# Adaptive layer-norm block with gated scan attention and top-2 experts

A Trainium2 kernel in raw Bass, and a series of changes to it. Each change is traced through the code, then its result is given.

The kernel first sweeps over groups of two 128-token tiles as a software pipeline: in step `s` the engines work on groups `s - 2` to `s + 2`, with buffers chosen by parity `r` or `q` and one PSUM bank for each product, except that the logits share `BX` with the transposed `xn`. The sweep normalises, projects, scans with a decay, gates, adds the residual into `x1`, stores `h2` rows to DRAM and computes router logits. After routing, gpsimd gathers token rows for each expert in four chunks, the tensor, scalar and vector engines apply the two layers with weights split into high and low parts, and gpsimd scatters the rows to `y_dram`. A last loop loads the two results for each token, scales and adds them, and stores the output. Every engine runs its own instruction stream, and only counting semaphores order them; `need` skips a constant count of zero or less and issues every run-time count.

## The inputs

The reference program's inputs, by name, type and shape:

~~~text
L0_attn_x: float32 [4, 1024, 256]
L0_attn_Wq: float32 [256, 256]
L0_attn_Wv: float32 [256, 256]
L0_attn_Wo: float32 [256, 256]
L0_attn_Wg: float32 [256, 256]
L0_attn_beta: float32 [16]
L0_attn_ln_gamma: float32 [256]
L0_attn_ln_beta: float32 [256]
L0_ffn_Wg: float32 [256, 8]
L0_ffn_bg: float32 [8]
L0_ffn_W1: float32 [8, 256, 1024]
L0_ffn_b1: float32 [8, 1024]
L0_ffn_W2: float32 [8, 1024, 256]
L0_ffn_b2: float32 [8, 256]
L0_c: float32 [4, 256]
L0_wmod: float32 [256, 1536]
~~~

## The kernel

This version passes the check below. Parts that the changes do not touch are left out, as marked.

~~~python
from contextlib import ExitStack
import concourse.bass as bass
from concourse import mybir
F32 = mybir.dt.float32
F32R = mybir.dt.float32r
BF16 = mybir.dt.bfloat16
I32 = mybir.dt.int32
U32 = mybir.dt.uint32
ALU = mybir.AluOpType
ACT = mybir.ActivationFunctionType
AX_X = mybir.AxisListType.X
P = 128
def adaln_block(nc, x, attn_wT, ln_gamma, ln_beta, beta_ch, router_w, router_b, w1, b1, w2, b2, cT, wmod, out):
    B, S, D = x.shape
    E, _, F = w1.shape
    TOKENS = B * S
    KD = D // P
    KF = F // P
    TILES = TOKENS // P
    TG = 2
    GT = TG * P
    GROUPS = TILES // TG
    GPB = S // GT
    EPS = 1e-5
    TOPK = 2
    CAP = -((-12 * TOKENS * TOPK) // (10 * E))
    ET = -(-CAP // P)
    J = TOPK * TILES
    LAST_COLS = CAP + CAP % 2 - (ET - 1) * P
    CHUNKS = [(0, 2, 2 * P), (7, 3, 2 * P + LAST_COLS), (2, 3, 3 * P), (5, 2, 2 * P)]
    NCH = len(CHUNKS)
    TILES_BEFORE = [sum(n for _, n, _ in CHUNKS[:c]) for c in range(NCH + 1)]
    assert TILES_BEFORE[-1] == ET
    MAXC = [max(CHUNKS[c][2] for c in range(NCH) if c % 2 == r) for r in range(2)]
    NEG = -3.0e38
    x_t = x.rearrange("b (t p) d -> p (b t) d", p=P)
    out_t = out.rearrange("b (t p) d -> p (b t) d", p=P)
    h2_dram = nc.dram_tensor("h2_rows", [TOKENS, D], F32, kind="Internal").ap()
    y_dram = nc.dram_tensor("y_rows", [TOPK * TOKENS, D], F32, kind="Internal").ap()
    mod_dram = nc.dram_tensor("mod_rows", [B, 4 * D], F32, kind="Internal").ap()
# ... lines 41 to 43 left out
    with keep:
        def sem(name):
            return keep.enter_context(nc.semaphore(name))
        def sb(name, shape, dt=F32, stack=keep):
            return stack.enter_context(nc.sbuf_tensor(name, shape, dt))
        psum = keep.enter_context(nc.psum_tensor("psum", [P, 8, 512], F32))
        X = sb("X", [P, TILES, D])
        LG = sb("LG", [P, TILES, E])
        gate1 = sb("gate1", [P, TILES])
        gate2 = sb("gate2", [P, TILES])
        GB = sb("GB", [P, B, D])
        W1raw = sb("W1raw", [P, KD, F])
# ... lines 56 to 60 left out
        sidx = sb("sidx", [P, E, ET], I32)
        early = ExitStack()
        wraw = sb("wraw", [P, 4, KD, D], F32, early)
        wos = sb("wos", [P, KD, D], F32, early)
        wm = sb("wm", [P, KD, 6 * D], F32, early)
        modr = sb("modr", [B, 4, D], F32, early)
        mag = sb("mag", [B, 2, D], F32, early)
        modraw = sb("modraw", [B, 2, D], F32, early)
        sgn = sb("sgn", [B, 2, D], F32, early)
        early.close()
        W1hi = sb("W1hi", [P, KD, F], F32R)
        W1lo = sb("W1lo", [P, KD, F], F32R)
        W2hi = sb("W2hi", [P, KF, D], F32R)
        W2lo = sb("W2lo", [P, KF, D], F32R)
        sa_ = ExitStack()
        zeros = sb("zeros", [P, 256], F32, sa_)
        ct = sb("ct", [P, KD, B], F32, sa_)
        sct = sb("sct", [P, KD, B], F32, sa_)
        lamraw = sb("lamraw", [P, KD], F32, sa_)
        whi = sb("whi", [P, 3, KD, D], F32R, sa_)
        wlo = sb("wlo", [P, 3, KD, D], F32R, sa_)
        wohi = sb("wohi", [P, B, KD, D], F32R, sa_)
        wolo = sb("wolo", [P, B, KD, D], F32R, sa_)
        MB = sb("MB", [P, B, 3, D], F32, sa_)
        modc = sb("modc", [P, 2, KD, B], F32, sa_)
        gcol = sb("gcol", [P, KD], F32, sa_)
        bcol = sb("bcol", [P, KD], F32, sa_)
        go = sb("go", [P, 1], F32, sa_)
        lam = sb("lam", [P, KD], F32, sa_)
        lamt = sb("lamt", [P, KD, GT], F32, sa_)
        neghalf = sb("neghalf", [P, TG], F32, sa_)
        rw = sb("rw", [P, KD, E], F32, sa_)
        rb = sb("rb", [P, E], F32, sa_)
        state = sb("state", [P, KD, 2 * GT + 1], F32, sa_)
        def two(name, shape, dt=F32):
            return [sb(f"{name}{r}", shape, dt, sa_) for r in range(2)]
        st = {n: two(f"st_{n}", [P, TG, 6]) for n in "xyh"}
        mv = {n: two(f"mv_{n}", [P, TG, 2]) for n in "xyh"}
# ... lines 99 to 121 left out
        OH = sb("OH", [P, J, E], BF16, sr)
# ... lines 123 to 148 left out
        NC = E * ET
        JC = 16
# ... lines 151 to 163 left out
        NG = 4
# ... lines 165 to 170 left out
        NT = 4
# ... lines 172 to 177 left out
        s_mod_in = sem("mod_inputs_in")
        s_small = sem("small_inputs_in")
        s_modout = sem("mod_rows_out")
        s_mb = sem("mod_broadcast_in")
        s_w1 = sem("w1_in")
        s_w2 = sem("w2_in")
        s_b2 = sem("b2_in")
        s_zero = sem("y_rows_zeroed")
        s_h2out = [sem(f"h2_out{r}") for r in range(2)]
        s_gat = [sem(f"gathered{c}") for c in range(NCH)]
        s_sca = [sem(f"scattered{c}") for c in range(NCH)]
        s_yin = [sem(f"y_in{r}") for r in range(2)]
        s_out = [sem(f"out{r}") for r in range(2)]
        (s_pc, s_sct, s_modps, s_modcps, s_modrow, s_modc, s_lam, s_lamt, s_whi, s_wlo, s_wo, s_wohi, s_zeros,
         s_w1hi, s_w1lo, s_w2hi, s_w2lo) = (sem(n) for n in (
            "pool_constants", "silu_c", "mod_rows_psum", "mod_cols_psum", "mod_rows", "mod_cols", "decay", "decay_tile",
            "attn_w_hi", "attn_w_lo", "wo_scaled_lo", "wo_hi", "zero_tile", "w1_hi", "w1_lo", "w2_hi", "w2_lo"))
        s_st = {n: sem(f"stats_{n}") for n in "xyh"}
        s_mv = {n: sem(f"meanvar_{n}") for n in "xyh"}
        s_rs = {n: sem(f"rstd_{n}") for n in "xyh"}
        (s_xn, s_xT, s_h32, s_hhi, s_hlo, s_v, s_q, s_g, s_state, s_y, s_gate, s_yT, s_yn, s_ynT, s_z, s_zg, s_zghi,
         s_zglo, s_o, s_x1, s_xn2, s_h2m, s_h2, s_h2T, s_h2Ts, s_lg, s_lgs) = (sem(n) for n in (
            "xn", "xT", "h32", "h_hi", "h_lo", "v_psum", "q_psum", "g_psum", "state", "y", "gate", "yT", "yn", "ynT",
            "z", "zg", "zg_hi", "zg_lo", "o_psum", "x1", "xn2", "h2_scaled", "h2", "h2T_psum", "h2T", "logits_psum",
            "logits"))
        s_go = sem("constants_ready")
        s_tick = sem("waits_held")
        s_modt, s_rc, s_dl, s_ohd, s_cs, s_ybz, s_x1c = (sem(n) for n in (
            "mod_parts", "routing_constants", "logit_delta", "chosen_experts", "tile_sums", "y_tile_cleared", "x1_kept"))
        (s_rv, s_exp, s_cnt, s_oh, s_ohp, s_ohj, s_slots, s_idx) = (sem(n) for n in (
            "routing_steps", "exp_delta", "counts_psum", "onehots", "onehots_p", "onehots_j", "slots_psum", "index_tables"))
        (s_tr, s_thi, s_tlo, s_w1ps, s_gelu, s_ghi, s_glo, s_w2ps, s_yb, s_gcur, s_scur) = (sem(n) for n in (
            "rowsT_psum", "rowsT_hi", "rowsT_lo", "w1_psum", "gelu", "gelu_hi", "gelu_lo", "w2_psum", "y_tile",
            "gather_indices", "scatter_indices"))
        (s_yg, s_ys, s_yw, s_yo) = (sem(n) for n in ("y0_gated", "y_sum", "y_scaled", "out_tile"))
        def need(eng, s, count):
            if not isinstance(count, int) or count > 0:
                eng.wait_ge(s, count)
        def hold(eng):
            eng.sem_inc(s_tick, 1)
        def f32(ap):
            return ap.bitcast(F32)
        def product(eng, dst, terms, done=None):
            n = len(terms)
            for i, (lh, ll, rh, rl) in enumerate(terms):
                eng.matmul(dst, lh, rh, start=(i == 0), stop=False)
                eng.matmul(dst, lh, rl, start=False, stop=False)
                mm = eng.matmul(dst, ll, rh, start=False, stop=(i == n - 1))
            if done is not None:
                mm.then_inc(done, 1)
        def sweep(eng, step):
            for s in range(-2, 4):
                step(s, s % 2)
            with eng.Fori(2, GROUPS // 2 - 1) as i:
                step(2 * i, 0)
                step(2 * i + 1, 1)
            for s in range(GROUPS - 2, GROUPS + 2):
                step(s, s % 2)
        def has(g):
            return not isinstance(g, int) or 0 <= g < GROUPS
        def stats(eng, n, g, r, src):
            hold(eng)
            for t in range(TG):
                eng.bn_stats(st[n][r][:, t, :], src[t]).then_inc(s_st[n], 1)
            eng.wait_ge(s_st[n], TG * g + TG)
            need(eng, s_rs[n], RSN[n] * (g - 1))
            hold(eng)
            for t in range(TG):
                eng.bn_aggr(mv[n][r][:, t, :], st[n][r][:, t, :]).then_inc(s_mv[n], 1)
        RSN = {"x": 4, "y": 4, "h": 3}
        def rstd(eng, n, g, r):
            eng.wait_ge(s_mv[n], TG * g + TG)
            hold(eng)
            eng.tensor_scalar(ve[n][r][:], mv[n][r][:, :, 1], EPS, None, ALU.add).then_inc(s_rs[n], 1)
            eng.tensor_scalar(nm[n][r][:], mv[n][r][:, :, 0], -1.0, None, ALU.mult).then_inc(s_rs[n], 1)
            eng.wait_ge(s_rs[n], RSN[n] * g + 2)
            eng.tensor_tensor(rs[n][r][:], ve[n][r][:], neghalf[:], ALU.pow).then_inc(s_rs[n], 1)
            if n != "h":
                eng.wait_ge(s_rs[n], RSN[n] * g + 3)
                eng.tensor_tensor(nr[n][r][:], nm[n][r][:], rs[n][r][:], ALU.mult).then_inc(s_rs[n], 1)
        BX, BV, BQ, BG, BY, BN, BO, BH = range(8)
        def bank(b):
            return psum[:, b, :].rearrange("p (k n) -> p k n", k=2)
        block = keep.enter_context(nc.Block())
        @block.sync
        def _(sp):
            sp.dma_start(X[:, 0:4, :], x_t[:, 0:4, :]).then_inc(s_x, 16)
            sp.dma_start(wraw[:], attn_wT).then_inc(s_attnw, 16)
            sp.wait_ge(s_modrow, 4)
            sp.dma_start(mod_dram, modr[:].rearrange("b j d -> b (j d)")).then_inc(s_modout, 16)
            sp.wait_ge(s_modout, 16)
            mod_rows = mod_dram.rearrange("b (j d) -> b j d", j=4)
            sp.dma_start(MB[:], mod_rows[:, 0:3, :].partition_broadcast(P)).then_inc(s_mb, 16)
            sp.dma_start(GB[:], mod_rows[:, 3, :].partition_broadcast(P)).then_inc(s_mb, 16)
            with sp.Fori(1, TILES // 4) as i:
                sp.wait_ge(s_x, 16 * i)
                sp.dma_start(X[:, bass.ds(4 * i, 4), :], x_t[:, bass.ds(4 * i, 4), :]).then_inc(s_x, 16)
            sp.wait_ge(s_x, 16 * (TILES // 4))
            sp.wait_ge(s_zeros, 1)
            sp.dma_start(y_dram.rearrange("(p r c) d -> p r (c d)", p=P, c=1),
                         zeros[:].unsqueeze(1).broadcast_to([P, TOPK * TOKENS // P, D])).then_inc(s_zero, 16)
            sp.dma_start(W1raw[:], w1[0].rearrange("(k p) f -> p k f", p=P)).then_inc(s_w1, 16)
            sp.dma_start(W2raw[:], w2[0].rearrange("(k p) d -> p k d", p=P)).then_inc(s_w2, 16)
            sp.dma_start(b2r[:], b2.partition_broadcast(P)).then_inc(s_b2, 16)
            def store_h2(g, r):
                sp.wait_ge(s_h2, TG * (g + 1))
                need(sp, s_h2out[r], 16 * (g // 2))
                sp.dma_start(h2_t[:, bass.ds(TG * g, TG), :], h2[r][:]).then_inc(s_h2out[r], 16)
            store_h2(0, 0)
            store_h2(1, 1)
            with sp.Fori(1, GROUPS // 2) as i:
                store_h2(2 * i, 0)
                store_h2(2 * i + 1, 1)
            with sp.Fori(1, E) as e:
                sp.wait_ge(s_w1hi, KD * e)
                sp.wait_ge(s_w1lo, KD * e)
                sp.dma_start(W1raw[:], w1[e].rearrange("(k p) f -> p k f", p=P)).then_inc(s_w1, 16)
                sp.wait_ge(s_w2hi, KD * e)
                sp.wait_ge(s_w2lo, KD * e)
                sp.dma_start(W2raw[:], w2[e].rearrange("(k p) d -> p k d", p=P)).then_inc(s_w2, 16)
            for c, (_, n, _) in enumerate(CHUNKS):
                sp.wait_ge(s_sca[c], 16 * n * E)
            def load_y(g, r):
                if not isinstance(g, int):
                    sp.wait_ge(s_yg, NT * (g - 1))
                    sp.wait_ge(s_ys, NT * (g - 1))
                sp.dma_start(y0[r][:], y_t[:, bass.ds(NT * g, NT), :]).then_inc(s_yin[r], 16)
                sp.dma_start(y1[r][:], y_t[:, bass.ds(TILES + NT * g, NT), :]).then_inc(s_yin[r], 16)
            load_y(0, 0)
            load_y(1, 1)
            with sp.Fori(1, TILES // NT // 2) as i:
                load_y(2 * i, 0)
                load_y(2 * i + 1, 1)
        @block.gpsimd
        def _(pool):
            pool.memset(zeros[:], 0.0).then_inc(s_zeros, 1)
            pool.memset(ident[:], 0.0).then_inc(s_pc, 1)
            pool.wait_ge(s_pc, 1)
# ... lines 316 to 319 left out
            pool.wait_ge(s_pc, 4)
            pool.memset(go[:], 0.0).then_inc(s_go, 1)
            pool.wait_ge(s_zeros, 1)
            pool.wait_ge(s_lam, 1)
# ... lines 324 to 326 left out
            def scale_wo(b):
# ... lines 328 to 331 left out
                for k in range(KD):
                    pool.tensor_tensor(wos[:, k, :], wraw[:, 3, k, :], MB[:, b, 0, :], ALU.mult).then_inc(s_wo, 1)
                pool.wait_ge(s_wohi, b + 1)
                pool.wait_ge(s_wo, 3 * b + 2)
                pool.tensor_tensor(wolo[:, b], wos[:], f32(wohi[:, b]), ALU.subtract).then_inc(s_wo, 1)
            def split_first(i):
                if i < KD:
# ... lines 339 to 349 left out
            def step(s, r):
                if has(s):
                    need(pool, s_yn, TG * (s - 1))
                    rstd(pool, "y", s, r)
                g, q = s - 1, 1 - r
                if has(g):
                    need(pool, s_h2, TG * (g - 1))
                    rstd(pool, "h", g, q)
                    pool.wait_ge(s_rs["h"], RSN["h"] * g + RSN["h"])
                    hold(pool)
                    for t in range(TG):
                        pool.tensor_scalar(xn2[q][:, t, :], x1[q][:, t, :], nm["h"][q][:, t:t + 1],
                                           rs["h"][q][:, t:t + 1], ALU.add, ALU.mult).then_inc(s_xn2, 1)
                    if isinstance(g, int) and g == 0:
                        pool.wait_ge(s_mb, 16 * 2)
                    b = g // GPB
                    pool.wait_ge(s_xn2, TG * g + TG)
                    for t in range(TG):
                        pool.tensor_tensor(xn2[q][:, t, :], xn2[q][:, t, :], MB[:, b, 2, :], ALU.mult)\
                            .then_inc(s_h2m, 1)
                    need(pool, s_h2T, g - 1)
                    need(pool, s_h2out[q], 16 * (g // 2))
                    pool.wait_ge(s_h2m, TG * g + TG)
                    for t in range(TG):
                        pool.tensor_tensor(h2[q][:, t, :], xn2[q][:, t, :], MB[:, b, 1, :], ALU.add)\
                            .then_inc(s_h2, 1)
                    pool.tensor_copy(X[:, bass.ds(TG * g, TG), :], x1[q][:]).then_inc(s_x1c, 1)
                if has(s + 2):
                    need(pool, s_xn, TG * (s + 1))
                    rstd(pool, "x", s + 2, r)
                if isinstance(s, int) and 0 <= s < B:
                    scale_wo(s)
                if isinstance(s, int) and s >= GROUPS - 2:
                    split_first(s - (GROUPS - 2))
# ... lines 384 to 407 left out
            for r in range(2):
                pool.wait_ge(s_h2out[r], 16 * (GROUPS // 2))
            pool.wait_ge(s_zero, 16)
            def gather(e, c):
                t0, n, _ = CHUNKS[c]
                need(pool, s_gat[c], 16 * n * e)
                pool.tensor_copy(gcur[:, t0:t0 + n], gidx[:, e, t0:t0 + n]).then_inc(s_gcur, 1)
                pool.wait_ge(s_gcur, NCH * e + c + 1)
                need(pool, s_tr, NCH * (e - 1) + c + 1)
                hold(pool)
                for t in range(t0, t0 + n):
                    pool.indirect_dma_start(
                        out=xg[:, t, :], out_offset=None, in_=h2_dram,
                        in_offset=bass.IndirectOffsetOnAxis(ap=gcur[:, t:t + 1].bitcast(U32), axis=0),
                        bounds_check=TOKENS - 1, oob_is_err=False).then_inc(s_gat[c], 16)
            def scatter(e, c):
                t0, n, _ = CHUNKS[c]
                need(pool, s_sca[c], 16 * n * e)
                pool.tensor_copy(scur[:, t0:t0 + n], sidx[:, e, t0:t0 + n]).then_inc(s_scur, 1)
                pool.wait_ge(s_scur, NCH * e + c + 1)
                for i in range(n):
                    t = t0 + i
                    pool.wait_ge(s_yb, ET * e + TILES_BEFORE[c] + i + 1)
                    hold(pool)
                    pool.indirect_dma_start(
                        out=y_dram, out_offset=bass.IndirectOffsetOnAxis(ap=scur[:, t:t + 1].bitcast(U32), axis=0),
                        in_=yb[:, t, :], in_offset=None,
                        bounds_check=TOPK * TOKENS - 1, oob_is_err=False).then_inc(s_sca[c], 16)
            def expert(e, first, last):
                for c in range(NCH):
                    if not last:
                        gather(e + 1, c)
                    if c > 0:
                        scatter(e, c - 1)
                    elif not first:
                        scatter(e - 1, NCH - 1)
            for c in range(NCH):
                gather(0, c)
            expert(0, True, False)
            expert(1, False, False)
            with pool.Fori(2, E - 1) as e:
                expert(e, False, False)
            expert(E - 1, False, True)
            scatter(E - 1, NCH - 1)
            def scale_y(g, r):
                pool.wait_ge(s_ys, NT * (g + 1))
                need(pool, s_yo, g - 1)
                pool.tensor_tensor(yw[r][:], ys[r][:], GB[:, g * NT * P // S, :].unsqueeze(1).broadcast_to([P, NT, D]),
                                   ALU.mult).then_inc(s_yw, 1)
            scale_y(0, 0)
            scale_y(1, 1)
            with pool.Fori(1, TILES // NT // 2) as i:
                scale_y(2 * i, 0)
                scale_y(2 * i + 1, 1)
        @block.scalar
        def _(act):
            act.dma_start(ct[:], cT).then_inc(s_mod_in, 16)
            act.dma_start(wm[:], wmod.rearrange("(k p) n -> p k n", p=P)).then_inc(s_mod_in, 16)
            act.dma_start(lamraw[:], beta_ch).then_inc(s_small, 16)
            act.dma_start(gcol[:], ln_gamma).then_inc(s_small, 16)
            act.dma_start(bcol[:], ln_beta).then_inc(s_small, 16)
            act.dma_start(rw[:], router_w).then_inc(s_small, 16)
            act.dma_start(rb[:], router_b.partition_broadcast(P)).then_inc(s_small, 16)
            act.dma_start(b1c[:], b1).then_inc(s_small, 16)
            act.wait_ge(s_small, 16 * 6)
            act.activation(lam[:], lamraw[:], ACT.Sigmoid).then_inc(s_lam, 1)
            act.wait_ge(s_mod_in, 32)
            act.activation(sct[:], ct[:], ACT.Silu).then_inc(s_sct, 1)
            act.wait_ge(s_attnw, 16)
            for w in range(3):
                act.activation(whi[:, w], wraw[:, w], ACT.Copy).then_inc(s_whi, 1)
            def step(s, r):
                q = 1 - r
                g = s - 1
                if has(g):
                    act.wait_ge(s_ynT, g + 1)
                    need(act, s_zg, g - 1)
                    for k in range(KD):
                        act.activation(z[q][:, k, :], bank(BN)[:, k, :], ACT.Identity, bias=bcol[:, k:k + 1],
# ... lines 487 to 496 left out
                if has(g):
                    act.wait_ge(s_g, g + 1)
                    need(act, s_zg, g - 1)
                    act.activation(gate[r][:], bank(BG), ACT.Silu).then_inc(s_gate, 1)
                g = s - 1
                if has(g):
                    act.wait_ge(s_zg, g + 1)
                    need(act, s_o, g - 1)
                    act.activation(zghi[q][:], zg[q][:], ACT.Copy).then_inc(s_zghi, 1)
                g = s + 1
                if has(g):
                    b = g // GPB
                    act.wait_ge(s_xT, g + 1)
                    need(act, s_hlo, g - 1)
                    if isinstance(g, int) and g == 0:
                        act.wait_ge(s_modc, 2)
                    hold(act)
                    for k in range(KD):
                        act.activation(h32[q][:, k, :], bank(BX)[:, k, :], ACT.Identity,
# ... lines 516 to 518 left out
                    need(act, s_g, g - 1)
                    act.activation(hhi[q][:], h32[q][:], ACT.Copy).then_inc(s_hhi, 1)
                g = s - 2
                if has(g):
                    act.wait_ge(s_h2T, g + 1)
                    need(act, s_lg, g - 1)
                    act.activation(h2T[r][:], bank(BH), ACT.Copy).then_inc(s_h2Ts, 1)
                g = s
                if has(g):
                    act.wait_ge(s_rs["y"], RSN["y"] * (g + 1))
                    need(act, s_ynT, g - 1)
                    for t in range(TG):
                        act.activation(yn[r][:, t, :], bank(BY)[:, t, :], ACT.Identity, bias=nr["y"][r][:, t:t + 1],
                                       scale=rs["y"][r][:, t:t + 1]).then_inc(s_yn, 1)
                if isinstance(s, int) and 0 <= s < B:
                    act.wait_ge(s_wo, 3 * s + 2)
                    act.activation(wohi[:, s], wos[:], ACT.Copy).then_inc(s_wohi, 1)
                if isinstance(s, int) and s >= GROUPS - 2:
                    i = s - (GROUPS - 2)
                    if i < KD:
                        act.wait_ge(s_w1, 16)
                        act.activation(W1hi[:, i, :], W1raw[:, i, :], ACT.Copy).then_inc(s_w1hi, 1)
                    else:
                        half = slice((i - KD) * KF // 2, (i - KD + 1) * KF // 2)
                        act.wait_ge(s_w2, 16)
                        act.activation(W2hi[:, half, :], W2raw[:, half, :], ACT.Copy).then_inc(s_w2hi, 1)
            sweep(act, step)
            act.wait_ge(s_dl, 1)
            act.activation(rm["ex"][:], rm["dl"][:], ACT.Exp).then_inc(s_exp, 1)
            act.wait_ge(s_rc, 11)
            for n in range(J // JC):
                js = slice(n * JC, n * JC + JC)
                act.wait_ge(s_oh, 2 * n + 2)
                act.activation(ohcp[:, js, 0, :], oheq[:, js, :], ACT.Copy, scale=pcol[:, 0:1]).then_inc(s_ohp, 1)
            def rows_hi(e, c):
                _, _, n = CHUNKS[c]
# ... lines 555 to 557 left out
                for k in range(KD):
                    act.activation(hThi[c % 2][:, k, 0:n], psum[:, 6 + k, 0:n], ACT.Copy).then_inc(s_thi, 1)
            def expert(e, first, last):
                for c in range(NCH):
                    _, _, n = CHUNKS[c]
                    q = NCH * e + c
                    for m in range(KF):
                        act.wait_ge(s_w1ps, KF * q + m + 1)
                        need(act, s_glo, KF * q + m + 1 - NG)
                        hold(act)
                        act.activation(g32[m % NG][:, 0:n], psum[:, m % 4, 0:n], ACT.Gelu_apprx_tanh,
                                       bias=b1c[:, e, m:m + 1]).then_inc(s_gelu, 1)
                    if c == NCH - 1 and not last:
                        act.wait_ge(s_w1, 16 * (e + 2))
                        act.wait_ge(s_w1ps, KF * NCH * (e + 1))
                        for k in range(KD):
                            act.activation(W1hi[:, k, :], W1raw[:, k, :], ACT.Copy).then_inc(s_w1hi, 1)
                    if c + 1 < NCH:
                        rows_hi(e, c + 1)
                    elif not last:
                        rows_hi(e + 1, 0)
                    if c == 0 and not first:
                        act.wait_ge(s_w2, 16 * (e + 1))
                        act.wait_ge(s_w2ps, ET * e)
                        for k in range(2):
                            half = slice(k * KF // 2, (k + 1) * KF // 2)
                            act.activation(W2hi[:, half, :], W2raw[:, half, :], ACT.Copy).then_inc(s_w2hi, 1)
            act.wait_ge(s_idx, 1)
            rows_hi(0, 0)
            expert(0, True, False)
            with act.Fori(1, E - 1) as e:
                expert(e, False, False)
            expert(E - 1, False, True)
            def gate_y(g, r):
                act.wait_ge(s_yin[r], 32 * (g // 2 + 1))
                need(act, s_ys, NT * (g - 1))
                hold(act)
                for t in range(NT):
                    act.activation(yg[r][:, t, :], y0[r][:, t, :], ACT.Copy, scale=gate1[:, bass.ds(NT * g + t, 1)])\
                        .then_inc(s_yg, 1)
            def store(g, r):
                act.wait_ge(s_yo, g + 1)
                need(act, s_out[r], 16 * (g // 2))
                act.dma_start(out_t[:, bass.ds(NT * g, NT), :], yo[r][:]).then_inc(s_out[r], 16)
            gate_y(0, 0)
            gate_y(1, 1)
            store(0, 0)
            gate_y(2, 0)
            store(1, 1)
            gate_y(3, 1)
            with act.Fori(2, TILES // NT // 2) as i:
                store(2 * i - 2, 0)
                gate_y(2 * i, 0)
                store(2 * i - 1, 1)
                gate_y(2 * i + 1, 1)
            for g in (TILES // NT - 2, TILES // NT - 1):
                store(g, g % 2)
            for r in range(2):
                act.wait_ge(s_out[r], 16 * (TILES // NT // 2))
        @block.tensor
        def _(pe):
# ... lines 619 to 644 left out
            def step(s, r):
                q = 1 - r
                g = s
                if has(g):
                    if isinstance(g, int) and g == 0:
                        pe.wait_ge(s_wlo, 3)
                    pe.wait_ge(s_hhi, g + 1)
                    pe.wait_ge(s_hlo, g + 1)
                    need(pe, s_state, KD * g)
                    project(1, g, r, s_v, bank(BV))
                    need(pe, s_y, g)
                    project(0, g, r, s_q, bank(BQ))
                g = s - 1
                if has(g):
                    pe.wait_ge(s_yn, TG * (g + 1))
                    need(pe, s_z, KD * g)
                    turn(bank(BN), yn[q], q).then_inc(s_ynT, 1)
                g = s
                if has(g):
                    need(pe, s_gate, g)
                    project(2, g, r, s_g, bank(BG))
                    pe.wait_ge(s_y, g + 1)
                    need(pe, s_yn, TG * g)
                    turn(bank(BY), ysb[r], r).then_inc(s_yT, 1)
                g = s + 1
                if has(g):
                    pe.wait_ge(s_xn, TG * (g + 1))
                    need(pe, s_h32, KD * g)
                    need(pe, s_lgs, g - 3)
                    turn(bank(BX), xn[q], q).then_inc(s_xT, 1)
                g = s - 2
                if has(g):
                    pe.wait_ge(s_h2, TG * (g + 1))
                    need(pe, s_h2Ts, g)
                    turn(bank(BH), h2[r], r).then_inc(s_h2T, 1)
                g = s - 1
                if has(g):
                    b = g // GPB
                    pe.wait_ge(s_zghi, g + 1)
                    pe.wait_ge(s_zglo, g + 1)
                    need(pe, s_x1, g)
                    if isinstance(g, int):
                        pe.wait_ge(s_wo, 3 * min(g // GPB + 1, B))
                    else:
                        pe.wait_ge(s_wo, 3 * B)
                    for t in range(TG):
                        ts = slice(t * P, (t + 1) * P)
                        product(pe, bank(BO)[:, t, :], [(zghi[q][:, k, ts], zglo[q][:, k, ts], wohi[:, b, k, :],
                                                         wolo[:, b, k, :]) for k in range(KD)],
                                s_o if t == TG - 1 else None)
                g = s - 2
                if has(g):
                    pe.wait_ge(s_h2Ts, g + 1)
                    need(pe, s_lgs, g)
                    pe.wait_ge(s_h32, KD * (min(g + 4, GROUPS) if isinstance(g, int) else g + 4))
                    for t in range(TG):
                        for k in range(KD):
                            mm = pe.matmul(psum[:, BX, t * E:(t + 1) * E], h2T[r][:, k, t * P:(t + 1) * P], rw[:, k, :],
                                           start=(k == 0), stop=(k == KD - 1))
                    mm.then_inc(s_lg, 1)
            sweep(pe, step)
            pe.wait_ge(s_ohd, 2)
            pe.wait_ge(s_rc, 11)
# ... lines 708 to 740 left out
            def down(e, c):
# ... lines 742 to 746 left out
                for i in range(nt):
                    T = ET * e + TILES_BEFORE[c] + i
                    cols = slice(i * P, min((i + 1) * P, n))
                    M = cols.stop - cols.start
                    need(pe, s_yb, T - 1)
                    product(pe, psum[0:M, 4 + (TILES_BEFORE[c] + i) % 2, 0:D],
                            [(ghi[r][:, m, cols], glo[r][:, m, cols], W2hi[:, m, :], W2lo[:, m, :])
                             for m in range(KF)], s_w2ps)
            def expert(e, first, last):
                for c in range(NCH):
                    up(e, c)
                    if c + 1 < NCH:
                        rows(e, c + 1)
                    elif not last:
                        rows(e + 1, 0)
                    if c > 0:
                        down(e, c - 1)
                    elif not first:
                        down(e - 1, NCH - 1)
# ... lines 766 to 773 left out
        def _(v):
# ... lines 775 to 798 left out
            def step(s, r):
                q = 1 - r
                g = s
                if has(g):
                    v.wait_ge(s_v, g + 1)
                    need(v, s_state, KD * g)
                    if isinstance(g, int) and g == 0:
                        v.wait_ge(s_lamt, KD)
                        v.wait_ge(s_pc, 4)
                    for k in range(KD):
                        if r == 1:
                            init = state[:, k, GT - 1:GT]
                        else:
                            new = (g // 2) % (GPB // 2)
                            if isinstance(g, int):
                                at = 2 * GT - min(new, 1)
                            else:
                                at = 2 * GT - new
                            init = state[:, k, bass.ds(at, 1)]
                        v.tensor_tensor_scan(state[:, k, r * GT:(r + 1) * GT], lamt[:, k, :], bank(BV)[:, k, :],
                                             init, ALU.mult, ALU.add).then_inc(s_state, 1)
                    v.wait_ge(s_q, g + 1)
                    v.wait_ge(s_state, KD * (g + 1))
                    need(v, s_yT, g - 1)
                    v.tensor_tensor(ysb[r][:], bank(BQ), state[:, :, r * GT:(r + 1) * GT], ALU.mult).then_inc(s_y, 1)
                g = s - 1
                if has(g):
                    v.wait_ge(s_z, KD * (g + 1))
                    v.wait_ge(s_gate, g + 1)
                    need(v, s_zghi, g - 1)
                    v.tensor_tensor(zg[q][:], z[q][:], gate[q][:], ALU.mult).then_inc(s_zg, 1)
                    v.wait_ge(s_zghi, g + 1)
                    need(v, s_o, g - 1)
                    v.tensor_tensor(zglo[q][:], zg[q][:], f32(zghi[q][:]), ALU.subtract).then_inc(s_zglo, 1)
                g = s
                if has(g):
                    v.wait_ge(s_yT, g + 1)
                    stats(v, "y", g, r, [bank(BY)[:, t, :] for t in range(TG)])
                g = s + 1
                if has(g):
                    v.wait_ge(s_hhi, g + 1)
                    need(v, s_g, g - 1)
                    v.tensor_tensor(hlo[q][:], h32[q][:], f32(hhi[q][:]), ALU.subtract).then_inc(s_hlo, 1)
                g = s - 1
                if has(g):
                    v.wait_ge(s_o, g + 1)
                    need(v, s_x1c, g - 1)
                    v.tensor_tensor(x1[q][:], X[:, bass.ds(TG * g, TG), :], bank(BO), ALU.add).then_inc(s_x1, 1)
                    v.wait_ge(s_x1, g + 1)
                    stats(v, "h", g, q, [x1[q][:, t, :] for t in range(TG)])
                g = s - 2
                if has(g):
                    v.wait_ge(s_lg, g + 1)
                    v.tensor_tensor(LG[:, bass.ds(TG * g, TG), :],
                                    psum[:, BX, 0:TG * E].rearrange("p (t e) -> p t e", t=TG),
                                    rb[:].unsqueeze(1).broadcast_to([P, TG, E]), ALU.add).then_inc(s_lgs, 1)
                g = s + 2
                if has(g):
                    v.wait_ge(s_x, 16 * (TG * g // 4 + 1))
                    stats(v, "x", g, r, [X[:, TG * g + t, :] for t in range(TG)])
# ... lines 859 to 864 left out
            def over_e(ap):
                return ap.unsqueeze(2).broadcast_to([P, ap.shape[1], E])
            v.wait_ge(s_lgs, GROUPS)
            for r in range(2):
                v.wait_ge(s_h2out[r], 16 * (GROUPS // 2))
            v.wait_ge(s_zero, 16)
            v.wait_ge(s_w2lo, 2)
            v.wait_ge(s_h2Ts, GROUPS)
            link(v.tensor_reduce(rm["m1"][:], LG[:], AX_X, ALU.max))
            v.wait_ge(s_rc, 11)
            for n, lg in (("1", LG[:]), ("2", rt["lg2"][:])):
# ... lines 876 to 885 left out
                k = int(n) - 1
                v.tensor_copy(OH[:, k * TILES:(k + 1) * TILES, :], rt["oh" + n][:]).then_inc(s_ohd, 1)
            v.wait_ge(s_ohd, 2)
            link(v.tensor_tensor(ohe[:], OH[:], eio[:].unsqueeze(1).broadcast_to([P, J, E]), ALU.mult))
# ... lines 890 to 927 left out
            def rows_lo(e, c):
                _, _, n = CHUNKS[c]
                q = NCH * e + c
                v.wait_ge(s_thi, KD * (q + 1))
                need(v, s_w1ps, KF * (q - 1))
                for k in range(KD):
                    v.tensor_tensor(hTlo[c % 2][:, k, 0:n], psum[:, 6 + k, 0:n], f32(hThi[c % 2][:, k, 0:n]),
                                    ALU.subtract).then_inc(s_tlo, 1)
            def outputs(e, c):
                t0, nt, n = CHUNKS[c]
                need(v, s_sca[c], 16 * nt * e)
                for i in range(nt):
                    T = ET * e + TILES_BEFORE[c] + i
                    M = min(P, n - i * P)
                    v.wait_ge(s_w2ps, T + 1)
                    v.tensor_tensor(yb[0:M, t0 + i, :], psum[0:M, 4 + (TILES_BEFORE[c] + i) % 2, 0:D], b2r[0:M, e, :],
                                    ALU.add).then_inc(s_yb, 1)
            def expert(e, first, last):
                for c in range(NCH):
                    _, _, n = CHUNKS[c]
                    q, r = NCH * e + c, c % 2
                    need(v, s_w2ps, ET * e + TILES_BEFORE[c - 1] if c >= 1 else ET * (e - 1) + TILES_BEFORE[NCH - 1])
                    for m in range(KF):
                        v.wait_ge(s_gelu, KF * q + m + 1)
                        v.tensor_copy(ghi[r][:, m, 0:n], g32[m % NG][:, 0:n]).then_inc(s_ghi, 1)
                        v.wait_ge(s_ghi, KF * q + m + 1)
                        v.tensor_tensor(glo[r][:, m, 0:n], g32[m % NG][:, 0:n], f32(ghi[r][:, m, 0:n]), ALU.subtract)\
                            .then_inc(s_glo, 1)
                    if c == NCH - 1 and not last:
                        for k in range(KD):
                            v.wait_ge(s_w1hi, KD * (e + 1) + k + 1)
                            v.tensor_tensor(W1lo[:, k, :], W1raw[:, k, :], f32(W1hi[:, k, :]), ALU.subtract)\
                                .then_inc(s_w1lo, 1)
                    if c + 1 < NCH:
                        rows_lo(e, c + 1)
                    elif not last:
                        rows_lo(e + 1, 0)
                    if c > 0:
                        outputs(e, c - 1)
                    elif not first:
                        outputs(e - 1, NCH - 1)
                    if c == 0 and not first:
                        for k in range(2):
                            half = slice(k * KF // 2, (k + 1) * KF // 2)
                            v.wait_ge(s_w2hi, 2 * e + k + 1)
                            v.tensor_tensor(W2lo[:, half, :], W2raw[:, half, :], f32(W2hi[:, half, :]), ALU.subtract)\
                                .then_inc(s_w2lo, 1)
            v.wait_ge(s_idx, 1)
            v.wait_ge(s_ybz, 1)
            v.wait_ge(s_b2, 16)
            rows_lo(0, 0)
            expert(0, True, False)
            expert(1, False, False)
            with v.Fori(2, E - 1) as e:
                expert(e, False, False)
            expert(E - 1, False, True)
            outputs(E - 1, NCH - 1)
            def add_y(g, r):
                v.wait_ge(s_yin[r], 32 * (g // 2 + 1))
                need(v, s_yw, g - 1)
                for t in range(NT):
                    v.wait_ge(s_yg, NT * g + t + 1)
                    v.scalar_tensor_tensor(out=ys[r][:, t, :], in0=y1[r][:, t, :], scalar=gate2[:, bass.ds(NT * g + t, 1)],
                                           in1=yg[r][:, t, :], op0=ALU.mult, op1=ALU.add).then_inc(s_ys, 1)
            def finish(g, r):
                v.wait_ge(s_yw, g + 1)
                need(v, s_out[r], 16 * (g // 2))
                v.tensor_tensor(yo[r][:], yw[r][:], X[:, bass.ds(NT * g, NT), :], ALU.add).then_inc(s_yo, 1)
            add_y(0, 0)
            add_y(1, 1)
            finish(0, 0)
            add_y(2, 0)
            finish(1, 1)
            add_y(3, 1)
            with v.Fori(2, TILES // NT // 2) as i:
                finish(2 * i - 2, 0)
                add_y(2 * i, 0)
                finish(2 * i - 1, 1)
                add_y(2 * i + 1, 1)
            for g in (TILES // NT - 2, TILES // NT - 1):
                finish(g, g % 2)
def kernel(**inputs):
    import numpy as _np
    import concourse.bacc as _bacc
    from concourse import mybir as _mybir
    from concourse.bass_utils import run_bass_kernel_spmd as _run
    a = {k: _np.asarray(v) for k, v in inputs.items()}
    D = a["L0_attn_x"].shape[-1]
    K = D // P
# ... lines 1017 to 1019 left out
    E, F = a["L0_ffn_b1"].shape
# ... lines 1021 to 1037 left out
    for name in arrays:
        arrays[name] = _np.ascontiguousarray(arrays[name])
        args[name] = nc.dram_tensor(name, arrays[name].shape, _mybir.dt.from_np(arrays[name].dtype),
                                    kind="ExternalInput").ap()
    out = nc.dram_tensor("out", a["L0_attn_x"].shape, F32, kind="ExternalOutput").ap()
# ... lines 1043 to 1046 left out
~~~

## The check

Each version is built for the chip and then run in the instruction-level simulator with its race detector on. The run must end, and the outputs must be finite and agree with the reference within bounds. A version can fail by a data race (a PSUM bank conflict among them), a semaphore race, a deadlock, NaN or inf, wrong values, a read of memory that it has not written, or a refusal by the build. The simulator fills memory that was never written with NaN and refuses most reads of bytes that still belong to an earlier tile.

## Change 1, to the kernel above

~~~diff
--- before.py
+++ after.py
@@ -283,9 +283,7 @@
                 sp.wait_ge(s_h2, TG * (g + 1))
                 need(sp, s_h2out[r], 16 * (g // 2))
                 sp.dma_start(h2_t[:, bass.ds(TG * g, TG), :], h2[r][:]).then_inc(s_h2out[r], 16)
-            store_h2(0, 0)
-            store_h2(1, 1)
-            with sp.Fori(1, GROUPS // 2) as i:
+            with sp.Fori(0, GROUPS // 2) as i:
                 store_h2(2 * i, 0)
                 store_h2(2 * i + 1, 1)
             with sp.Fori(1, E) as e:
@@ -444,8 +442,7 @@
             for c in range(NCH):
                 gather(0, c)
             expert(0, True, False)
-            expert(1, False, False)
-            with pool.Fori(2, E - 1) as e:
+            with pool.Fori(1, E - 1) as e:
                 expert(e, False, False)
             expert(E - 1, False, True)
             scatter(E - 1, NCH - 1)
@@ -601,11 +598,7 @@
                 act.dma_start(out_t[:, bass.ds(NT * g, NT), :], yo[r][:]).then_inc(s_out[r], 16)
             gate_y(0, 0)
             gate_y(1, 1)
-            store(0, 0)
-            gate_y(2, 0)
-            store(1, 1)
-            gate_y(3, 1)
-            with act.Fori(2, TILES // NT // 2) as i:
+            with act.Fori(1, TILES // NT // 2) as i:
                 store(2 * i - 2, 0)
                 gate_y(2 * i, 0)
                 store(2 * i - 1, 1)
@@ -695,7 +688,6 @@
                 g = s - 2
                 if has(g):
                     pe.wait_ge(s_h2Ts, g + 1)
-                    need(pe, s_lgs, g)
                     pe.wait_ge(s_h32, KD * (min(g + 4, GROUPS) if isinstance(g, int) else g + 4))
                     for t in range(TG):
                         for k in range(KD):
@@ -977,8 +969,7 @@
             v.wait_ge(s_b2, 16)
             rows_lo(0, 0)
             expert(0, True, False)
-            expert(1, False, False)
-            with v.Fori(2, E - 1) as e:
+            with v.Fori(1, E - 1) as e:
                 expert(e, False, False)
             expert(E - 1, False, True)
             outputs(E - 1, NCH - 1)
@@ -995,11 +986,7 @@
                 v.tensor_tensor(yo[r][:], yw[r][:], X[:, bass.ds(NT * g, NT), :], ALU.add).then_inc(s_yo, 1)
             add_y(0, 0)
             add_y(1, 1)
-            finish(0, 0)
-            add_y(2, 0)
-            finish(1, 1)
-            add_y(3, 1)
-            with v.Fori(2, TILES // NT // 2) as i:
+            with v.Fori(1, TILES // NT // 2) as i:
                 finish(2 * i - 2, 0)
                 add_y(2 * i, 0)
                 finish(2 * i - 1, 1)
~~~

The change folds peeled first iterations into the loops of `store_h2`, `expert`, `store`/`gate_y` and `finish`/`add_y`, and drops `need(pe, s_lgs, g)` before the logits matmuls. Two things are to be checked: whether each logits matmul into bank `BX` is still ordered after the vector engine's read of the preceding group's logits, and whether the waits with run-time counts hold in each loop's new first iteration.

In step `s` the tensor engine writes the logits of group `s - 2` into bank `BX`; the vector engine reads them in its own step `s` and raises `s_lgs`. Through step `GROUPS - 2` the transpose block for group `s + 1` still issues `need(pe, s_lgs, g - 3)`, whose count `s - 2` equals the dropped one. In steps `GROUPS - 1` and `GROUPS`, `pe.wait_ge(s_zglo, g + 1)` names a vector instruction of step `s`, behind the preceding read.

Step `GROUPS + 1` keeps only the blocks for `g = s - 2`, which wait on `s_h2`, `s_h2Ts` and `s_h32`. `s_h2` leads through `rstd(pool, "h", g, q)` to the "h" statistics of group `GROUPS - 1`. The vector engine issues those just before it reads the logits of group `GROUPS - 2`. So the matmuls of group `GROUPS - 1` are unordered with that read, in one bank and the same quadrants, which the Trainium skill's page "PSUM — Partial Sum Buffer" names a collision.

The loops hold: where a peeled call skipped a zero count, the wait for at least 0 passes at once.

Verdict: it fails with a data race.

Result: the version failed with a data race.

~~~text
PsumBankConflict: PSUM bank conflict (core 0): PE WRITE(psum) and the earlier DVE READ(psum) both use PSUM bank 0, partitions 0-31, and nothing orders them: the earlier instruction is DVE instruction #334 and engine PE is only synchronized with DVE instructions through #333. Two engines may not access one 2048-byte PSUM bank within the same 32-partition quadrant at the same time, reads included and whether or not their bytes overlap (here partitions 0-127 on DVE and 0-127 on PE): the bank is one single-ported RAM per partition and the hardware does not arbitrate. On trn2 the NEFF runs to completion and NRT reports TRAINIUM_NC_ERROR_TYPE_PSUM_COLLISION (NRT_EXEC_COMPLETED_WITH_ERR, code 1004), a colliding read can return corrupted data and a colliding Activation or DVE write is mostly dropped; measured for every pairing of a PE write, an Activation read or write and a DVE read or write in one block, clean across quadrants and across banks. Order the two with a semaphore wait, or put them on different banks. (neuron-cc's scheduler fences such pairs, in a pass concourse does not run; Tile serializes the accesses to each PSUM bank.)
[cut]
~~~

## Change 2, to the kernel above

~~~diff
--- before.py
+++ after.py
@@ -601,11 +601,7 @@
                 act.dma_start(out_t[:, bass.ds(NT * g, NT), :], yo[r][:]).then_inc(s_out[r], 16)
             gate_y(0, 0)
             gate_y(1, 1)
-            store(0, 0)
-            gate_y(2, 0)
-            store(1, 1)
-            gate_y(3, 1)
-            with act.Fori(2, TILES // NT // 2) as i:
+            with act.Fori(1, TILES // NT // 2) as i:
                 store(2 * i - 2, 0)
                 gate_y(2 * i, 0)
                 store(2 * i - 1, 1)
~~~

The change removes the peeled `store` and `gate_y` calls for the first pairs on the scalar engine and starts the loop at 1. Two things are to be checked: whether the wait on `s_out[r]` in `store` lets groups 0 and 1 proceed when its run-time count is zero, and whether the order of `store` and `gate_y` still matches what `s_yo`, `s_ys` and `s_yin` expect.

In the loop `g` is `2 * i - 2` or `2 * i - 1`, not an `int`, so `need(act, s_out[r], 16 * (g // 2))` always issues its wait. At `i = 1` the groups are 0 and 1, and `g // 2` is 0 for both. The semaphore starts at 0, so a wait for at least 0 passes. No earlier DMA has read `yo[0]` or `yo[1]`, so these two stores have nothing to wait for there.

The body at `i = 1` issues `store` of 0, `gate_y` of 2, `store` of 1 and `gate_y` of 3, the order of the removed lines. `store` of 0 needs `s_yo` at 1. `finish(0, 0)` gives it after `s_yw` at 1, which needs `s_ys` at 4. Of this part's scalar calls those sums need only `gate_y(0, 0)`, and `add_y(1, 1)` ahead of `finish(0, 0)` needs only `gate_y(0, 0)` and `gate_y(1, 1)`; both are issued earlier.

`gate_y` of 2 waits for `s_yin[0]` at 64, four loads of 16, and for `s_ys` at 4, when `yg[0]` is free. The loop stores groups 0 to `TILES // NT - 3`, and the tail stores the last two.

Verdict: it passes the check.

Result: the version passed the check.

## Change 3, on top of change 2

~~~diff
--- before.py
+++ after.py
@@ -280,12 +280,10 @@
             sp.dma_start(W2raw[:], w2[0].rearrange("(k p) d -> p k d", p=P)).then_inc(s_w2, 16)
             sp.dma_start(b2r[:], b2.partition_broadcast(P)).then_inc(s_b2, 16)
             def store_h2(g, r):
-                sp.wait_ge(s_h2, TG * (g + 1))
+                sp.wait_ge(s_h2, g + 1)
                 need(sp, s_h2out[r], 16 * (g // 2))
                 sp.dma_start(h2_t[:, bass.ds(TG * g, TG), :], h2[r][:]).then_inc(s_h2out[r], 16)
-            store_h2(0, 0)
-            store_h2(1, 1)
-            with sp.Fori(1, GROUPS // 2) as i:
+            with sp.Fori(0, GROUPS // 2) as i:
                 store_h2(2 * i, 0)
                 store_h2(2 * i + 1, 1)
             with sp.Fori(1, E) as e:
@@ -444,8 +442,7 @@
             for c in range(NCH):
                 gather(0, c)
             expert(0, True, False)
-            expert(1, False, False)
-            with pool.Fori(2, E - 1) as e:
+            with pool.Fori(1, E - 1) as e:
                 expert(e, False, False)
             expert(E - 1, False, True)
             scatter(E - 1, NCH - 1)
@@ -691,7 +688,6 @@
                 g = s - 2
                 if has(g):
                     pe.wait_ge(s_h2Ts, g + 1)
-                    need(pe, s_lgs, g)
                     pe.wait_ge(s_h32, KD * (min(g + 4, GROUPS) if isinstance(g, int) else g + 4))
                     for t in range(TG):
                         for k in range(KD):
@@ -973,8 +969,7 @@
             v.wait_ge(s_b2, 16)
             rows_lo(0, 0)
             expert(0, True, False)
-            expert(1, False, False)
-            with v.Fori(2, E - 1) as e:
+            with v.Fori(1, E - 1) as e:
                 expert(e, False, False)
             expert(E - 1, False, True)
             outputs(E - 1, NCH - 1)
@@ -991,11 +986,7 @@
                 v.tensor_tensor(yo[r][:], yw[r][:], X[:, bass.ds(NT * g, NT), :], ALU.add).then_inc(s_yo, 1)
             add_y(0, 0)
             add_y(1, 1)
-            finish(0, 0)
-            add_y(2, 0)
-            finish(1, 1)
-            add_y(3, 1)
-            with v.Fori(2, TILES // NT // 2) as i:
+            with v.Fori(1, TILES // NT // 2) as i:
                 finish(2 * i - 2, 0)
                 add_y(2 * i, 0)
                 finish(2 * i - 1, 1)
~~~

The change makes `store_h2` wait for `s_h2` at `g + 1`, drops `need(pe, s_lgs, g)`, and folds peeled iterations of `store_h2`, `expert` and `finish`/`add_y` into their loops. Two things are to be checked: whether `s_h2` at `g + 1` means that both tiles of group `g` are in `h2[r]`, and whether each logits matmul into `BX` follows the vector engine's read of the preceding logits.

Gpsimd fills `h2[q]` one tile at a time: for each `t` in `range(TG)` a `tensor_tensor` writes `h2[q][:, t, :]` and raises `s_h2` by 1. Group `g` is therefore complete at `2 * (g + 1)`. `store_h2` now waits for `g + 1`, and its DMA reads the whole of `h2[r]`, both tiles.

In the loop's first trip group 0 needs a count of 1, which the write of tile 0 alone supplies. The wait on `s_h2out[0]` has count 0 and passes. The sync engine's earlier waits, on `s_modrow`, `s_modout`, `s_x` and `s_zeros`, do not name these writes. The DMA thus reads tile 1 of `h2[0]` with nothing ordering it after gpsimd's write of that tile. Group 1's count of 2 is met by group 0 alone.

The logits place holds a second fault. In step `GROUPS + 1` no other wait of the tensor engine reaches the vector engine's read of group `GROUPS - 2` in `BX`. That is the sweep's last step, whereas group 0's store becomes ready in gpsimd's step 1, so the `h2` race is met first.

Verdict: it fails with a data race.

Result: the version failed with a data race.

~~~text
RaceCondition: Single-core race (core 0)
READ(h2_0) without proper synchronization with prior op WRITE(h2_0) which is Pool instruction #45, but this READ is only synchronized with Pool instructions through #44. The current op is SDMA packets on HWDGE queue of SP (qSPDynamicHW) engines 0,1,2,3,4,5,6,7,8,9,10,11,12,13,14,15 (#16 on engine 0).
Prior Instruction I-281 :  PL TensorTensor out=[dt.float32@h2_0_set+256:[[512, 128], [1, 256]]] in=[dt.float32@xn2_0_set+256:[[512, 128], [1, 256]], dt.float32@MB_set+256:[[3072, 128], [1, 256]]] op=AluOpType.add  update:S[h2]++1
[cut]
~~~

## Change 4, on top of change 2

~~~diff
--- before.py
+++ after.py
@@ -283,9 +283,7 @@
                 sp.wait_ge(s_h2, TG * (g + 1))
                 need(sp, s_h2out[r], 16 * (g // 2))
                 sp.dma_start(h2_t[:, bass.ds(TG * g, TG), :], h2[r][:]).then_inc(s_h2out[r], 16)
-            store_h2(0, 0)
-            store_h2(1, 1)
-            with sp.Fori(1, GROUPS // 2) as i:
+            with sp.Fori(0, GROUPS // 2) as i:
                 store_h2(2 * i, 0)
                 store_h2(2 * i + 1, 1)
             with sp.Fori(1, E) as e:
@@ -444,8 +442,7 @@
             for c in range(NCH):
                 gather(0, c)
             expert(0, True, False)
-            expert(1, False, False)
-            with pool.Fori(2, E - 1) as e:
+            with pool.Fori(1, E - 1) as e:
                 expert(e, False, False)
             expert(E - 1, False, True)
             scatter(E - 1, NCH - 1)
@@ -973,8 +970,7 @@
             v.wait_ge(s_b2, 16)
             rows_lo(0, 0)
             expert(0, True, False)
-            expert(1, False, False)
-            with v.Fori(2, E - 1) as e:
+            with v.Fori(1, E - 1) as e:
                 expert(e, False, False)
             expert(E - 1, False, True)
             outputs(E - 1, NCH - 1)
@@ -991,11 +987,7 @@
                 v.tensor_tensor(yo[r][:], yw[r][:], X[:, bass.ds(NT * g, NT), :], ALU.add).then_inc(s_yo, 1)
             add_y(0, 0)
             add_y(1, 1)
-            finish(0, 0)
-            add_y(2, 0)
-            finish(1, 1)
-            add_y(3, 1)
-            with v.Fori(2, TILES // NT // 2) as i:
+            with v.Fori(1, TILES // NT // 2) as i:
                 finish(2 * i - 2, 0)
                 add_y(2 * i, 0)
                 finish(2 * i - 1, 1)
~~~

The change folds the peeled first iterations of `store_h2`, of `expert` on the gpsimd and vector engines, and of `finish`/`add_y` into their loops. Two things are to be checked: whether the waits on `s_h2out`, `s_sca` and `s_out` let the new first iterations proceed where their run-time counts are zero, and whether the order of `finish` and `add_y` still agrees with `gate_y`, `scale_y` and `store`.

`need` issues a wait whenever its count is not an `int`. In the new first iterations the zero counts are these: `16 * (g // 2)` on `s_h2out[r]` for groups 0 and 1 is 0; `16 * n * e` and `16 * nt * e` on `s_sca` for expert 0, chunk 3, are 0; `16 * (g // 2)` on `s_out[r]` in `finish` of 0 and 1 is 0. Each passes on a semaphore at 0. They keep the stores from one `h2[r]` apart and guard the reuse of chunk 3's `scur` and `yb` tiles and of `yo[r]`; no earlier DMA has read any of these.

At `i = 1` the vector engine issues `finish` of 0, `add_y` of 2, `finish` of 1 and `add_y` of 3. `finish` of 0 needs `s_yw` at 1, which `scale_y(0, 0)` gives after `s_ys` at 4, the sums of `add_y(0, 0)`.

`add_y` of 2 needs `s_yg` up to 12 from `gate_y` of 2. On the scalar engine that follows `store` of 0, which needs `s_yo` at 1 from `finish` of 0, already issued. `scale_y` of 2 needs `s_ys` at 12 and `s_yo` at 1, so the chain runs forward and closes no circle.

Verdict: it passes the check.

Result: the version passed the check.

## Change 5, on top of change 4

~~~diff
--- before.py
+++ after.py
@@ -442,7 +442,8 @@
             for c in range(NCH):
                 gather(0, c)
             expert(0, True, False)
-            with pool.Fori(1, E - 1) as e:
+            expert(1, False, False)
+            with pool.Fori(2, E - 1) as e:
                 expert(e, False, False)
             expert(E - 1, False, True)
             scatter(E - 1, NCH - 1)
~~~

The change peels `expert(1, False, False)` out of the gpsimd loop again, which then starts at 2, while the vector loop still starts at 1. Two things are to be checked: whether the peeled `gather` and `scatter` keep every wait they need where `need` skips a zero count, and whether `s_gat`, `s_sca` and `s_yb` advance identically for the engines that loop over expert 1.

With a constant `e` of 1, `scatter(e - 1, NCH - 1)` computes 16 * 2 * 0 and `need` issues no wait on `s_sca[3]`. Chunk 3 has not been scattered before, so no DMA is reading its columns of `scur`. Every other count is positive and stays: `gather(2, c)` waits for `s_gat[c]` at `16 * n * 2` and `s_tr` at 5 to 8, and `scatter(1, c)` for chunks 0 to 2 waits for `s_sca[c]` at `16 * n`. The waits on `s_gcur`, `s_scur` and `s_yb` are plain `wait_ge` calls.

Each gather adds `16 * n` to `s_gat[c]` and each scatter `16 * n` to `s_sca[c]`, whether its call is peeled or looped. One peeled call and the trips for 2 to `E - 2` make the same `E - 2` calls as the vector engine's trips for 1 to `E - 2`.

The vector engine raises `s_yb` ten times for each expert. Gpsimd awaits 9 and 10 for expert 0, chunk 3, and then 11 and 12 for expert 1, chunk 0. The last call, `scatter(E - 1, NCH - 1)`, brings `s_sca[3]` to the `16 * n * E` that the sync engine awaits.

Verdict: it passes the check.

Result: the version passed the check.
